# A change to a kernel

A Trainium2 kernel in Tile. Each change is traced through the code before it is run; then its result is given, and at the end why.

## The inputs

From the reference program:

~~~python
kernel_name = 'mk_prb_d1_jaxref_r4_a6d52a'
~~~

The reference program's inputs, by name, type and shape:

~~~text
L0_attn_x: float32 [1, 4096, 256]
L0_attn_Wq: float32 [256, 256]
L0_attn_bq: float32 [256]
L0_attn_Wk: float32 [256, 256]
L0_attn_bk: float32 [256]
L0_attn_Wv: float32 [256, 256]
L0_attn_bv: float32 [256]
L0_attn_Wo: float32 [256, 256]
L0_attn_bo: float32 [256]
L0_attn_gamma: float32 [256]
L0_attn_beta: float32 [256]
L0_attn_W1: float32 [256, 1024]
L0_attn_b1: float32 [1024]
L0_attn_W2: float32 [1024, 256]
L0_attn_b2: float32 [256]
L0_ffn_gate_w: float32 [8, 256]
L0_ffn_gate_b: float32 [8]
L0_ffn_up_w: float32 [8, 816, 256]
L0_ffn_up_b: float32 [8, 816]
L0_ffn_gp_w: float32 [8, 816, 256]
L0_ffn_gp_b: float32 [8, 816]
L0_ffn_down_w: float32 [8, 256, 816]
L0_ffn_down_b: float32 [8, 256]
~~~

## The kernel

This version passes the check below. Parts that the changes do not touch are left out, as marked.

~~~python
from contextlib import ExitStack
import concourse.bass as bass
import concourse.tile as tile
from concourse import mybir
from concourse.masks import make_identity
from concourse._compat import with_exitstack
F32 = mybir.dt.float32
F16 = mybir.dt.float16
I32 = mybir.dt.int32
AF = mybir.ActivationFunctionType
ALU = mybir.AluOpType
AX = mybir.AxisListType
ET = mybir.EngineType
PSUM = bass.MemoryType.PSUM
P = 128
S = 4096
D = 256
DC = D // P
H = 8
DH = D // H
WIN = 64
F1 = 1024
FC1 = F1 // P
E = 8
FE = 816
FCE = -(-FE // P)
REM = FE % P
REM_UP = P // 2
FM = FE - REM
FCM = FM // P
FCH = FCM // 2
NT = S // P
G = 512
NG = S // G
TG = G // P
B = 2 * P
TB = B // P
TILES = (2 * S - E) // P + E
PAIRS = 2 * S // B
SINGLES = TILES - PAIRS * TB
MOST = S // B
MAYBE_PAIRS = (PAIRS - 2, PAIRS - 1)
MAYBE_SINGLES = (0, 1, 2)
PAIR = [(u * TB, TB, u) for u in range(PAIRS)]
SINGLE = [(PAIRS * TB + k, 1, PAIRS + k) for k in range(SINGLES)]
UNITS = [u for u in PAIR if u[2] not in MAYBE_PAIRS]
for _n, _k in enumerate(k for k in range(SINGLES) if k not in MAYBE_SINGLES):
    UNITS.insert(4 * _n + 3, SINGLE[_k])
ALWAYS = len(UNITS)
MAYBE = [SINGLE[0], PAIR[PAIRS - 2], SINGLE[1], PAIR[PAIRS - 1], SINGLE[2]]
UNITS += MAYBE
BLOCKS = len(UNITS)
GW, UW, RW, BW = 0, DC * FM, 2 * DC * FM, 2 * DC * FM + DC * P
GU = BW + 2 * FCM + 1
DN = FCE * D
HQ = 4
AHEAD = 4
WARM = 40
EPS = 1e-5
MASKED = -1e30
LOWEST = -3e38
@with_exitstack
def block_kernel(ctx: ExitStack, tc: tile.TileContext, a: dict, out: bass.AP):
# ... lines 64 to 66 left out
    def pool(stack, name, side=left, bufs=1, **kw):
        return stack.enter_context(
            tc.tile_pool(name=name, bufs=bufs, side=side, reuse_waits="tile", **kw)
        )
# ... lines 71 to 74 left out
    dram = ctx.enter_context(tc.tile_pool(name="dram", bufs=1, space=bass.MemoryType.DRAM))
    psm = ctx.enter_context(tc.tile_pool(name="psm", bufs=7, space=PSUM))
    pso = ctx.enter_context(tc.tile_pool(name="pso", bufs=1, space=PSUM))
    xnd = dram.tile([S, D], F32, tag="xnd", name="xnd")
    x1d = dram.tile([S, D], F32, tag="x1d", name="x1d")
    done = dram.tile([TILES * P, D], F32, tag="done", name="done")
    def rows(table, at, n):
        return table[at * P : (at + n) * P, :].rearrange("(t p) d -> p t d", p=P)
    def bank(name):
        return psm.tile([P, G], F32, tag="bank", name=name)
    def halves(pb):
        return pb.rearrange("p (t n) -> p t n", t=2)
    ident = const.tile([P, P], F32, tag="ident", name="ident")
# ... lines 88 to 92 left out
    def column(name, n, where=const, queue=nc.sync):
        t = where.tile([P, n], F32, tag=name, name=name)
        queue.dma_start(out=t, in_=a[name])
        return t
    def row(name, n=D, where=const, queue=nc.sync):
        t = where.tile([P, n], F32, tag=name, name=name)
        queue.dma_start(out=t, in_=a[name].partition_broadcast(P))
        return t
    def matrix(where, name, n, chunks, queue=nc.sync):
        t = where.tile([P, chunks, n], F32, tag=name, name=name)
        queue.dma_start(out=t, in_=a[name].rearrange("(c p) n -> p c n", p=P))
        return t
    slot = const.tile([P, 2, NT], I32, tag="slot", name="slot")
    share = const.tile([P, 2, NT], F32, tag="share", name="share")
    expert = const.tile([P, BLOCKS], I32, tag="expert", name="expert")
    expert_then = const.tile([P, BLOCKS], I32, tag="expert_then", name="expert_then")
    token = const.tile([P, TILES], I32, tag="token", name="token")
    used = const.tile([P, len(MAYBE)], I32, tag="used", name="used")
    mv2 = const.tile([P, NT, 2], F32, tag="mv2", name="mv2")
    def bcast(ap, n, at):
        shape = list(ap.shape)
        shape.insert(at, n)
        return ap.unsqueeze(at).to_broadcast(shape)
    eps = const.tile([P, 1], F32, tag="eps", name="eps")
    nc.gpsimd.memset(eps, EPS)
    def root_of(mv, n, name):
        y = small.tile([P, n], F32, tag=f"y{n}", name=f"y_{name}")
        nc.scalar.activation(y, mv[:, :, 1], AF.Sqrt, bias=eps)
        return y
    def rstd_of(mv, y, n, name):
        nc.vector.reciprocal(y, y)
        yield
        t = small.tile([P, n], F32, tag=f"t{n}", name=f"t_{name}")
        nc.vector.tensor_tensor(t, y, y, ALU.mult)
        yield
        nc.vector.scalar_tensor_tensor(t, mv[:, :, 1], EPS, t, ALU.add, ALU.mult)
        yield
        nc.vector.tensor_scalar(t, t, -0.5, 1.5, ALU.mult, ALU.add)
        yield
        r = small.tile([P, n], F32, tag=f"r{n}", name=f"r_{name}")
        nc.vector.tensor_tensor(r, y, t, ALU.mult)
        yield r
    def moments(mv, x, name):
        st = small.tile([P, 6], F32, tag="st", name=f"st_{name}")
        nc.vector.bn_stats(st, x)
        nc.vector.bn_aggr(mv, st)
    def expert_of(b):
        column = UNITS[b][2]
        table = expert_then if b < 2 and gus else expert
        return table[0:1, column : column + 1]
    gus, downs = {}, {}
    other = {}
    def load_gu(b):
        e = nc.sync.value_load(expert_of(b), min_val=0, max_val=E - 1)
        w = other.get(b, wexp).tile([P, GU], F32, tag="wg", name=f"wg{b}")
        nc.sync.dma_start(
            out=w, in_=a["gate_up"][bass.ds(e, 1), :, :].rearrange("e p n -> p (e n)")
        )
        return w
    def load_down(b):
        e = nc.sync.value_load(expert_of(b), min_val=0, max_val=E - 1)
        w = other.get(b, wexp).tile([P, DN], F32, tag="wd", name=f"wd{b}")
        nc.sync.dma_start(out=w, in_=a["down"][bass.ds(e, 1), :, :].rearrange("e p n -> p (e n)"))
        return w
    att = ctx.enter_context(ExitStack())
    wqkv = pool(att, "wqkv", right)
    mask = wqkv.tile([P, 3, 2 * P], F32, tag="mask", name="mask")
    first_keys = wqkv.tile([P, P], F32, tag="first_keys", name="first_keys")
    second_keys = wqkv.tile([P, P], F32, tag="second_keys", name="second_keys")
    bqs = wqkv.tile([P, DC], F32, tag="bqs", name="bqs")
    xnT = wqkv.tile([P, DC, S + 2 * WIN], F32, tag="xnT", name="xnT")
# ... lines 164 to 167 left out
    def project(w, c, lo, n, name):
        pb = bank(f"{name}_{c}")
        for k in range(DC):
            nc.tensor.matmul(
                pb[:, 0:n],
                w[:, k, c * P : (c + 1) * P],
                xnT[:, k, lo : lo + n],
                start=(k == 0),
                stop=(k == DC - 1),
            )
        return pb
    def keys(g, c):
        list(keys_(g, c))
    def queries(g, c):
        list(queries_(g, c))
    def values(b, n, early):
        list(values_(b, n, early))
    def keys_(g, c):
        n = G if g < NG else P
        if g < NG and c == 0:
            kts[g] = kv.tile([P, DC, G + P], F32, tag="kt", name=f"kt{g}", bufs=AHEAD + 1)
        pb = project(Wk, c, g * G, n, f"k{g}")
        yield
        bias = bk[:, c : c + 1]
        if g < NG:
            nc.scalar.activation(kts[g][:, c, 0:G], pb, AF.Identity, bias=bias)
        if g > 0:
            nc.scalar.activation(kts[g - 1][:, c, G:], pb[:, 0:P], AF.Identity, bias=bias)
    def queries_(g, c):
        if c == 0:
            qts[g] = kv.tile([P, DC, G], F32, tag="qt", name=f"qt{g}", bufs=AHEAD)
        pb = project(Wq, c, WIN + g * G, G, f"q{g}")
        yield
        nc.scalar.activation(
            qts[g][:, c, :], pb, AF.Identity, bias=bqs[:, c : c + 1], scale=float(DH) ** -0.5
        )
    def values_(b, n, early):
        vt = kv.tile([P, n, D], F32, tag=f"vt{n}", name=f"vt{b}", bufs=2 * AHEAD + 2 if n == 2 else 1)
# ... lines 206 to 225 left out
            def keep(base, step, channel, m=mask[:, kind, :]):
                nc.gpsimd.affine_select(
                    out=m,
                    in_=m,
                    compare_op=ALU.is_ge,
                    fill=MASKED,
                    base=base,
                    pattern=[[step, 2 * P]],
                    channel_multiplier=channel,
                )
# ... lines 236 to 252 left out
    with ExitStack() as early:
        route = pool(early, "route")
        def cube(name, n=1):
            shape = [P, NT, E] if n == 1 else [P, n, NT, E]
            return route.tile(shape, F32, tag=name, name=name)
        def col(name, n=1):
            shape = [P, NT] if n == 1 else [P, n, NT]
            return route.tile(shape, F32, tag=name, name=name)
        warm = small.tile([P, 1], F32, tag="warm", name="warm")
        nc.scalar.activation(warm, eps, AF.Sqrt)
        def counted(name, pattern, base, channel, shape, dtype=F32):
            whole = route.tile([P] + shape, I32, tag=f"{name}_i", name=f"{name}_i")
            nc.gpsimd.iota(whole, pattern, base=base, channel_multiplier=channel)
            t = route.tile([P] + shape, dtype, tag=name, name=name)
            nc.gpsimd.tensor_copy(t, whole)
            return t
        idx = counted("idx", [[0, NT], [1, E]], -E, 0, [NT, E])
        PAD = NT // 2
        run = [
            route.tile([P, PAD + NT, E], F16, tag=f"run{k}", name=f"run{k}") for k in range(2)
# ... lines 273 to 275 left out
        below = route.tile([P, P], F16, tag="below", name="below")
        ones = route.tile([P, P], F16, tag="ones", name="ones")
# ... lines 278 to 289 left out
        ends = [
            route.tile([P, 2, E + E], F32, tag=f"ends{k}", name=f"ends{k}") for k in range(2)
# ... lines 292 to 294 left out
        QT = NT // 2
        once = {n: counted(f"once{n}", [[1, n]], 0, 0, [n], F16) for n in (P, TILES)}
        number = counted("number", [[P, NT]], -S // 2, 1, [NT], F16)
        pair_i = route.tile([P, BLOCKS + 1], I32, tag="pair_i", name="pair_i")
# ... lines 299 to 302 left out
        pair_no = route.tile([P, BLOCKS + 1], F32, tag="pair_no", name="pair_no")
# ... lines 304 to 306 left out
        with ExitStack() as ln:
            xin = pool(ln, "xin", bufs=4)
            mvs, xs, xns, roots, scales = {}, {}, {}, {}, {}
            def load(g):
                xs[g] = xin.tile([P, TG, D], F32, tag="x", name=f"x{g}")
                nc.sync.dma_start(out=xs[g], in_=rows(a["x"], g * TG, TG))
            def scaling(g):
                r = None
                for r in rstd_of(mvs[g], roots[g], TG, f"a{g}"):
                    yield
                shift = small.tile([P, TG], F32, tag="shift", name=f"shift{g}")
                nc.vector.scalar_tensor_tensor(
                    shift, mvs[g][:, :, 0], -1.0, r, ALU.mult, ALU.mult
                )
                scales[g] = (r, shift)
            def stats(g):
                pieces = scaling(g - 1) if g > 1 else iter(())
                if g < NG:
                    mvs[g] = small.tile([P, TG, 2], F32, tag="mv", name=f"mv{g}")
                    sts = small.tile([P, TG, 6], F32, tag="sts", name=f"sts{g}")
# ... lines 327 to 335 left out
            def root(g):
                roots[g] = root_of(mvs[g], TG, f"a{g}")
            def normal(g):
                r, shift = scales[g]
                xns[g] = xin.tile([P, TG, D], F32, tag="xn", name=f"xn{g}", bufs=3)
# ... lines 341 to 368 left out
            def logits(g):
# ... lines 370 to 381 left out
                lt = route.tile([P, P], F32, tag="lt", name=f"lt{g}", bufs=2)
                return lt
            def logits_by_token(g, lt):
                nc.tensor.transpose(pls[g][:, P : 2 * P], lt, ident)
            def add_bias(g):
                pl = pls.pop(g)
                nc.vector.tensor_tensor(
                    lg[:, g * TG : (g + 1) * TG, :],
                    pl[:, P : 2 * P].rearrange("p (t n) -> p t n", t=TG)[:, :, 0:E],
                    bcast(gate_b, TG, 1),
                    ALU.add,
                )
            def work():
                for g in range(AHEAD + 1):
                    for c in range(DC):
                        yield keys_(g, c)
                    if g == AHEAD:
                        break
                    for c in range(DC):
                        yield queries_(g, c)
                    if g == 0:
                        list(values_(0, 1, True))
                    for t in range(1, TG, 2):
                        yield values_(g * TG + t, 2, True)
            def deal(n):
                for _ in range(n):
                    list(next(todo))
# ... lines 409 to 465 left out
        def repeated(n):
            t = onehot.tile([P, n, QT], F16, tag=f"all{n}", name=f"all{n}", bufs=1)
            nc.gpsimd.tensor_copy(t, bcast(once[n], QT, 2))
            return t
        row_of, col_of = repeated(P), repeated(TILES)
        make_mask()
        reach = route.tile([P, 2, len(MAYBE)], F32, tag="reach", name="reach")
        for n, (first, tiles, _) in enumerate(MAYBE):
            nc.gpsimd.memset(reach[:, 0, n : n + 1], float(first))
            nc.gpsimd.memset(reach[:, 1, n : n + 1], float(TILES - (first + tiles - 1)))
        def wide(t):
            return bcast(t, E, 2)
        hots = route.tile([P, 2, NT, E], F16, tag="hots", name="hots")
        def largest(k, values):
            most = col(f"most{k}")
            nc.vector.tensor_reduce(most, values, AX.X, ALU.max)
            equal = cube("equal")
            nc.vector.tensor_tensor(equal, values, wide(most), ALU.is_equal)
            nc.vector.tensor_tensor(equal, equal, idx, ALU.mult)
            first = col("first")
            nc.vector.tensor_reduce(first, equal, AX.X, ALU.min)
            nc.vector.tensor_tensor(hots[:, k], idx, wide(first), ALU.is_equal)
            return most
# ... lines 489 to 494 left out
        step, at = 1, 0
# ... lines 496 to 516 left out
        counts = route.tile([P, 2, E], F32, tag="counts", name="counts")
        nc.vector.tensor_copy(counts, count[:, 0 : 2 * E].rearrange("p (k e) -> p k e", k=2))
        more = route.tile([P, 2, E, MOST], F32, tag="more", name="more")
# ... lines 520 to 524 left out
        odd = route.tile([P, E], F32, tag="odd", name="odd")
# ... lines 526 to 528 left out
        step, at = 1, 0
# ... lines 530 to 538 left out
        odds = route.tile([P, E + 1], F32, tag="odds", name="odds")
# ... lines 540 to 544 left out
        base = route.tile([P, E], F32, tag="base", name="base")
# ... lines 546 to 548 left out
        jump = route.tile([P, E], F32, tag="jump", name="jump")
# ... lines 550 to 561 left out
        part = route.tile([P, 2, 2, NT], I32, tag="part", name="part")
        nc.vector.tensor_scalar(part[:, 0], slot, P - 1, None, ALU.bitwise_and)
        nc.vector.tensor_scalar(part[:, 1], slot, 7, None, ALU.arith_shift_right)
        part_f = route.tile([P, 2, 2, NT], F16, tag="part_f", name="part_f")
# ... lines 566 to 568 left out
        def ended(name, numbers, n, ends_at):
            t = route.tile([P, n, E - 1], F32, tag=name, name=name)
            nc.vector.tensor_tensor(
                t, bcast(numbers, E - 1, 2), bcast(ends_at, n, 1), ALU.is_ge
            )
            return t
        def experts():
            expert_f = route.tile([P, BLOCKS], F32, tag="expert_f", name="expert_f")
            of_odd = route.tile([P, SINGLES], F32, tag="of_odd", name="of_odd")
            paired = route.tile([P, SINGLES], F32, tag="paired", name="paired")
# ... lines 579 to 600 left out
        for n in range(4):
            k, q = n // 2, slice(n % 2 * QT, (n % 2 + 1) * QT)
            in_row = onehot.tile([P, P, QT], F16, tag="in_row", name=f"in_row{n}")
# ... lines 604 to 607 left out
            in_col = onehot.tile([P, TILES, QT], F16, tag="in_col", name=f"in_col{n}")
# ... lines 609 to 630 left out
        for made in todo:
            list(made)
        paired_tiles = route.tile([P, 1], F32, tag="paired_tiles", name="paired_tiles")
        nc.vector.tensor_scalar(paired_tiles, pairs_to[:, E - 1 :], float(TB), None, ALU.mult)
        taken = route.tile([P, 2, len(MAYBE)], F32, tag="taken", name="taken")
# ... lines 636 to 651 left out
    def own(b, tag, shape, **kw):
        where = he
        if b >= ALWAYS:
            where, tag, kw = late, f"{tag}{b}", {}
        return where.tile(shape, F32, tag=tag, name=f"{tag}_{b}", **kw)
    def gather(b):
        x = own(b, "xs", [P, UNITS[b][1] if b >= ALWAYS else TB, D], bufs=3)
        at, n, _ = UNITS[b]
        for t in range(n):
            i = at + t
            nc.gpsimd.indirect_dma_start(
                out=x[:, t, :],
                out_offset=None,
                in_=xnd,
                in_offset=bass.IndirectOffsetOnAxis(ap=token[:, i : i + 1], axis=0),
            )
        return x
    def turned(b, x):
        pt = halves(bank(f"pts{b}"))
        n = UNITS[b][1]
        for c in range(DC):
            for t in range(n):
                nc.tensor.transpose(
                    pt[:, c, t * P : (t + 1) * P], x[:, t, c * P : (c + 1) * P], ident
                )
        xT = own(b, "xsT", [P, DC, n * P if b >= ALWAYS else B])
        nc.scalar.copy(xT[:, :, 0 : n * P], pt[:, :, 0 : n * P])
        return xT[:, :, 0 : n * P]
    def chunk_of(f, w, xT, hT, pb, gs):
        for k, at in enumerate((GW, UW)):
            for c in range(DC):
# ... lines 683 to 694 left out
        )
    def rest_of(w, xT, hT, pb, gs):
        for c in range(DC):
            lo = RW + c * P
# ... lines 699 to 701 left out
        g, u, at = slice(0, REM), slice(REM_UP, REM_UP + REM), BW + 2 * FCM
        nc.scalar.activation(gs[u, :], pb[g, 0, :], AF.Identity, bias=w[g, at : at + 1])
        for t in range(hT.shape[2] // P):
            to, cols = (u if t else g), slice(t * P, (t + 1) * P)
            nc.vector.scalar_tensor_tensor(
                hT[to, FCM, cols], pb[u, 0, cols], w[u, at : at + 1], gs[u, cols], ALU.add, ALU.mult
            )
    def glu(b, f, w, xT, hT):
        n = UNITS[b][1] * P
        pb = halves(bank(f"gu{b}_{f}"))[:, :, 0:n]
        gs = he.tile([P, B], F32, tag="gs", name=f"gs{b}_{f}", bufs=3)[:, 0:n]
        chunk_of(f, w, xT, hT, pb, gs)
    def glu_rest(b, w, xT, hT):
        n = UNITS[b][1] * P
        pb = halves(bank(f"gr{b}"))[:, :, 0:n]
        gs = he.tile([P, B], F32, tag="gs", name=f"gr{b}", bufs=3)[:, 0:n]
        rest_of(w, xT, hT, pb, gs)
    def silu(hT, lo, hi, on=slice(0, P)):
        nc.scalar.activation(hT[on, lo:hi, :], hT[on, lo:hi, :], AF.Silu)
    def silu_rest(hT):
        for t in range(hT.shape[2] // P):
            silu(hT[:, :, t * P : (t + 1) * P], FCM, FCE, slice(t * REM_UP, t * REM_UP + REM))
    def results_rest(pds, w, hT):
        for t, pd in enumerate(pds):
            half = slice(t * REM_UP, (t + 1) * REM_UP)
            nc.tensor.matmul(
                pd,
                hT[half, FCM, t * P : (t + 1) * P],
                w[half, FCM * D : FCE * D],
                start=True,
                stop=False,
            )
    def results(pds, w, hT):
        for t, pd in enumerate(pds):
            for f in range(FCM):
                nc.tensor.matmul(
                    pd,
                    hT[:, f, t * P : (t + 1) * P],
                    w[:, f * D : (f + 1) * D],
                    start=False,
                    stop=(f == FCM - 1),
                )
    def blocks_of_weights(w):
        return w[:, 0 : FCM * D].rearrange("p (m e h n) -> p e h m n", e=2, h=2, n=P)
    def blocks_of_hidden(hT):
        return hT[:, 0:FCM, :].rearrange("p (m e) (t n) -> p t e m n", e=2, n=P)
    def sums_of_down(b, w):
        ts = he.tile([P, 3, FCH, P], F32, tag="ts", name=f"ts{b}", bufs=1)
        t2, t3, t4 = (ts[:, k] for k in range(3))
        m = blocks_of_weights(w)
        b11, b12, b21, b22 = m[:, 0, 0], m[:, 0, 1], m[:, 1, 0], m[:, 1, 1]
        t1 = b12
        for out_, left_, right_ in ((t3, b22, b12), (t1, b12, b11), (t2, b22, t1), (t4, b21, t2)):
            nc.gpsimd.tensor_tensor(out_, left_, right_, ALU.subtract)
        return ts
    def sums_of_experts_hidden(b, hT):
        ss = he.tile([P, 2, FCH, P], F32, tag="ss", name=f"ss{b}", bufs=1)
        s1, s2 = (ss[:, k] for k in range(2))
        m = blocks_of_hidden(hT)
        a11, a12, a21, a22 = m[:, 0, 0], m[:, 0, 1], m[:, 1, 0], m[:, 1, 1]
        nc.vector.tensor_tensor(s1, a21, a22, ALU.add)
        nc.vector.tensor_tensor(s2, s1, a11, ALU.subtract)
        nc.vector.tensor_tensor(a21, a11, a21, ALU.subtract)
        return ss
    def results_of_pair(b, pds, w, hT, ss, ts):
        n, m = blocks_of_hidden(hT), blocks_of_weights(w)
        c1, c2 = slice(0, P), slice(P, D)
        def product(to, left, right, start=False, stop=True):
            for f in range(FCH):
                nc.tensor.matmul(
                    to,
                    left[:, f, :],
                    right[:, f, :],
                    start=(start and f == 0),
                    stop=(stop and f == FCH - 1),
                )
        shared = bank(f"sh{b}").rearrange("p (k n) -> p k n", n=P)
        product(pds[0][:, c1], n[:, 0, 1], m[:, 1, 0], stop=False)
        nc.vector.tensor_tensor(n[:, 0, 1], n[:, 0, 1], ss[:, 1], ALU.subtract)
        product(pds[1][:, c1], n[:, 1, 1], ts[:, 2])
        product(shared[:, 0], n[:, 0, 0], m[:, 0, 0], True)
        product(shared[:, 1], ss[:, 1], ts[:, 0], True)
        product(shared[:, 2], n[:, 1, 0], ts[:, 1], True)
        product(shared[:, 3], ss[:, 0], m[:, 0, 1], True)
        product(pds[0][:, c2], n[:, 0, 1], m[:, 1, 1])
        return shared
    def summed_of_pair(y, pds, shared):
        q = y.rearrange("p t (h n) -> p (t h) n", n=P)
        nc.scalar.copy(q, shared)
        yield
        nc.vector.tensor_tensor(q[:, 1], q[:, 0], q[:, 1], ALU.add)
        nc.vector.tensor_tensor(q[:, 2], q[:, 1], q[:, 2], ALU.add)
        both = q.rearrange("p (t h) n -> p h t n", h=2)
        nc.vector.tensor_tensor(both[:, 1], q[:, 1:3], bcast(q[:, 3], 2, 1), ALU.add)
        for t, pd in enumerate(pds):
            nc.vector.tensor_tensor(y[:, t, :], pd, y[:, t, :], ALU.add)
    def summed(y, pds):
        for t, pd in enumerate(pds):
            nc.vector.tensor_copy(y[:, t, :], pd)
    def down_rest(b, w, hT):
        pds = [bank(f"pe{b}_{t}")[:, 0:D] for t in range(UNITS[b][1])]
        results_rest(pds, w, hT)
        return pds
    def down(b, pds, w, hT, sums=(None, None)):
        at, n, _ = UNITS[b]
        y = he.tile([P, TB, D], F32, tag="y", name=f"y{b}")[:, 0:n, :]
        if sums[0]:
            shared = results_of_pair(b, pds, w, hT, *sums)
            yield from summed_of_pair(y, pds, shared)
        else:
            results(pds, w, hT)
            yield
            summed(y, pds)
        nc.sync.dma_start(out=rows(done, at, n), in_=y)
    def whole(b, w, wd, xT, hT, banks, gss, y):
        _, n, _ = UNITS[b]
        n_in = n * P
        for k, f in enumerate([FCM] + list(range(FCM))):
            pb = halves(banks[k % 3])[:, :, 0:n_in]
            gs = gss[k % 3][:, 0:n_in]
            if f == FCM:
                rest_of(w, xT, hT, pb, gs)
            else:
                chunk_of(f, w, xT, hT, pb, gs)
            if f == FCM:
                silu_rest(hT)
            elif f % 2:
                silu(hT, f - 1, f + 1)
        pds = [banks[k][:, 0:D] for k in (3, 1)[:n]]
        results_rest(pds, wd, hT)
        results(pds, wd, hT)
        summed(y, pds)
    def scores(i, hq):
        g = i // TG
        ps = [halves(bank(f"ps{i}_{hq}_{hh}")) for hh in range(HQ)]
        for j in range(2):
            lo = (i + j) % TG * P
            for hh in range(HQ):
                r = slice(hh * DH, (hh + 1) * DH)
                nc.tensor.matmul(
                    ps[hh][:, j, :],
                    qts[g][r, hq, lo : lo + P],
                    kts[g][r, hq, lo : lo + 2 * P],
                    start=True,
                    stop=True,
                )
        kinds = 0 if i == 0 else 1, 2 if i == NT - 2 else 1
        pr = sp.tile([P, HQ, 2, 2 * P], F32, tag="pr", name=f"pr{i}_{hq}", bufs=1)
        nm = sp.tile([P, 2, HQ], F32, tag="nm", name=f"nm{i}_{hq}")
        sums = sp.tile([P, 2, HQ], F32, tag="sums", name=f"sums{i}_{hq}")
        for hh in range(HQ):
            for j in range(2):
                nc.vector.tensor_tensor_reduce(
                    out=pr[:, hh, j, :],
                    in0=ps[hh][:, j, :],
                    in1=mask[:, kinds[j], :],
                    scale=-1.0,
                    scalar=-LOWEST,
                    op0=ALU.add,
                    op1=ALU.min,
                    accum_out=nm[:, j, hh : hh + 1],
                )
        return pr, nm, sums
    def exps(pr, nm, sums, lo, hi):
        for n in range(lo, hi):
            hh, j = n // 2, n % 2
            nc.scalar.activation(
                pr[:, hh, j, :],
                pr[:, hh, j, :],
                AF.Exp,
                bias=nm[:, j, hh : hh + 1],
                scale=-1.0,
                accum_out=sums[:, j, hh : hh + 1],
            )
    def merge(pr, hh):
        first, second = pr[:, hh, :, 0:P], pr[:, hh, :, P:]
        nc.gpsimd.tensor_tensor(first, first, second, ALU.add)
        nc.gpsimd.tensor_tensor(second, second, bcast(ident, 2, 1), ALU.mult)
    def apart(i, hq):
        xd = sp.tile([P, 2, P], F32, tag="xd", name=f"xd{i}_{hq}", bufs=1)
        of = slice(hq * P, (hq + 1) * P)
        for j in range(2):
            nc.gpsimd.tensor_tensor(
                xd[:, j, :], vts[i + j + 1][:, of], vts[i + j][:, of], ALU.subtract
            )
        return xd
    def scale(i, hq, pr, sums):
        rec = sp.tile([P, 2, HQ], F32, tag="rec", name=f"rec{i}_{hq}")
        nc.vector.reciprocal(rec, sums)
        first = pr[:, :, :, 0:P]
        nc.vector.tensor_tensor(
            first, first, bcast(rec.rearrange("p j h -> p h j"), P, 3), ALU.mult
        )
        return rec
    def scale_rest(i, hq, pr, rec, xd):
        same = sp.tile([P, 2, HQ], F32, tag="same", name=f"same{i}_{hq}")
        nc.vector.tensor_reduce(
            same.rearrange("p j h -> p h j"), pr[:, :, :, P:], AX.X, ALU.add
        )
        nc.vector.tensor_tensor(same, same, rec, ALU.mult)
        xh = xd.rearrange("p j (h d) -> p j h d", h=HQ)
        nc.gpsimd.tensor_tensor(xh, xh, bcast(same, DH, 3), ALU.mult)
    def flip(i, hq, j, pr):
        pb = bank(f"pT{i}_{hq}_{j}")
        for hh in range(HQ):
            nc.tensor.transpose(pb[:, hh * P : (hh + 1) * P], pr[:, hh, j, 0:P], ident)
        prT = [pr[:, :, j, k * P : (k + 1) * P] for k in range(2)]
        for t, m in zip(prT, (first_keys, second_keys)):
            nc.vector.tensor_tensor(
                t, pb.rearrange("p (h q) -> p h q", h=HQ), bcast(m, HQ, 1), ALU.mult
            )
        return prT
    def flip_rest(i, hq, xd):
        pb = halves(bank(f"pX{i}_{hq}"))
        for j in range(2):
            nc.tensor.transpose(pb[:, j, 0:P], xd[:, j, :], ident)
        added = sp.tile([P, 2, P], F32, tag="added", name=f"added{i}_{hq}", bufs=1)
        nc.scalar.activation(added, pb[:, :, 0:P], AF.Identity, bias=bv[:, hq : hq + 1])
        return added
    def weigh(i, hq, j, prT, po):
        for k in range(2):
            for hh in range(HQ):
                h = hq * HQ + hh
                nc.tensor.matmul(
                    po[hh * DH : (hh + 1) * DH, j, hq, :],
                    vts[i + j + k][:, h * DH : (h + 1) * DH],
                    prT[k][:, hh, :],
                    start=(k == 0),
                    stop=(k == 1),
                )
    def outputs(i, hq, po, oT, added):
        nc.vector.tensor_tensor(oT[:, :, hq, :], po[:, :, hq, :], added, ALU.add)
    def residual_load(i):
        res = sp.tile([P, 2, D], F32, tag="res", name=f"res{i}")
        nc.sync.dma_start(out=res, in_=rows(xnd, i, 2))
        return res
    def residual(i, res):
        nc.gpsimd.tensor_tensor(res, res, bcast(bo, 2, 1), ALU.add)
    def closing(i, oT, res):
        pw = halves(bank(f"wo{i}"))
        for j in range(2):
            for c in range(DC):
                nc.tensor.matmul(
                    pw[:, j, :], oT[:, j, c, :], Wo[:, c, :], start=(c == 0), stop=(c == DC - 1)
                )
        nc.vector.tensor_tensor(res, pw, res, ALU.add)
        for j in range(2):
            moments(mv2[:, i + j, :], res[:, j, :], f"b{i + j}")
        nc.sync.dma_start(out=rows(x1d, i, 2), in_=res)
    def second_loads(g):
        acc = accp.tile([P, TG, D], F32, tag="acc", name=f"acc{g}")
        x2 = accp.tile([P, TG, D], F32, tag="x2", name=f"x2_{g}", bufs=2)
        nc.sync.dma_start(out=x2, in_=rows(x1d, g * TG, TG))
        nc.sync.dma_start(out=acc, in_=rows(a["x"], g * TG, TG))
        return acc, x2
    def second_norm(g, x2):
        for t in range(TG):
            i = g * TG + t
            nc.scalar.activation(
                x2[:, t, :],
                x2[:, t, :],
                AF.Identity,
                bias=shift2[:, i : i + 1],
                scale=r2[:, i : i + 1],
            )
    def second_base(g, acc, x2):
        scaled = accp.tile([P, TG, D], F32, tag="scaled", name=f"scaled{g}", bufs=1)
        nc.vector.tensor_tensor(acc, acc, bcast(beta_b2, TG, 1), ALU.add)
        nc.vector.tensor_tensor(scaled, x2, bcast(gamma, TG, 1), ALU.mult)
        nc.vector.tensor_tensor(acc, acc, scaled, ALU.add)
    def turned2(g, x2):
        x2T = turns.tile([P, DC, G], F32, tag="x2T", name=f"x2T{g}")
        for c in range(DC):
            pt = bank(f"pt2_{g}_{c}")
            for t in range(TG):
                nc.tensor.transpose(
                    pt[:, t * P : (t + 1) * P], x2[:, t, c * P : (c + 1) * P], ident
                )
            nc.scalar.activation(
                x2T[:, c, :], pt, AF.Identity, bias=beta_c[:, c : c + 1], scale=gamma_c[:, c : c + 1]
            )
        return x2T
    def hidden(g, x2T):
        hT = hf.tile([P, FC1, G], F32, tag="hf", name=f"hf{g}")
# ... lines 986 to 997 left out
    FH = FC1 // 2
    F_LO, F_HI = slice(0, FH), slice(FH, FC1)
    C1, C2 = slice(0, P), slice(P, D)
    def sums_of_weights():
        b11, b12, b21, b22 = W2[:, F_LO, C1], W2[:, F_LO, C2], W2[:, F_HI, C1], W2[:, F_HI, C2]
        t1, t2, t3, t4 = (V2[:, k] for k in range(4))
        for out_, left_, right_ in ((t1, b12, b11), (t2, b22, t1), (t3, b22, b12), (t4, b21, t2)):
            nc.gpsimd.tensor_tensor(out_, left_, right_, ALU.subtract)
    def sums_of_hidden(g, hT):
        v = hf.tile([P, 4, FH, B], F32, tag="hv", name=f"hv{g}")
        a11, a12, a21, a22 = hT[:, F_LO, 0:B], hT[:, F_HI, 0:B], hT[:, F_LO, B:], hT[:, F_HI, B:]
        s1, s2, s3, s4 = (v[:, k] for k in range(4))
        nc.vector.tensor_tensor(s1, a21, a22, ALU.add)
        nc.vector.tensor_tensor(s2, s1, a11, ALU.subtract)
        yield v
        nc.vector.tensor_tensor(s3, a11, a21, ALU.subtract)
        nc.vector.tensor_tensor(s4, a12, s2, ALU.subtract)
        yield
        return v
    def picked(g):
        ys = []
        for i in range(g * TG, (g + 1) * TG):
            for k in range(2):
                y = got.tile([P, D], F32, tag="got", name=f"got{i}_{k}")
                nc.gpsimd.indirect_dma_start(
                    out=y,
                    out_offset=None,
                    in_=done,
                    in_offset=bass.IndirectOffsetOnAxis(ap=slot[:, k, i : i + 1], axis=0),
                )
                ys.append(y)
        return ys
    def combined(g, acc, ys):
        for n, y in enumerate(ys):
            t, k = n // 2, n % 2
            i = g * TG + t
            nc.vector.scalar_tensor_tensor(
                acc[:, t, :], y, share[:, k, i : i + 1], acc[:, t, :], ALU.mult, ALU.add
            )
    def second(g, acc, hT, v):
        t1, t2 = slice(0, 2), slice(2, 4)
        u = hf.tile([P, 2, P], F32, tag="u", name=f"u{g}")
        def product(n, left, right):
            pb = bank(f"s{g}_{n}").rearrange("p (t n) -> p t n", n=P)[:, 0:2]
            for t in range(2):
                for f in range(FH):
                    nc.tensor.matmul(
                        pb[:, t, :],
                        left[:, f, t * P : (t + 1) * P],
                        right[:, f, :],
                        start=(f == 0),
                        stop=(f == FH - 1),
                    )
            return pb
        def add(t, cols, pb):
            nc.vector.tensor_tensor(acc[:, t, cols], pb, acc[:, t, cols], ALU.add)
        p1 = product(1, hT[:, F_LO, 0:B], W2[:, F_LO, C1])
        nc.scalar.copy(u, p1)
        add(t1, C1, u)
        yield
        p2 = product(2, hT[:, F_HI, 0:B], W2[:, F_HI, C1])
        add(t1, C1, p2)
        yield
        p6 = product(6, v[:, 1], V2[:, 1])
        nc.vector.tensor_tensor(u, p6, u, ALU.add)
        add(t1, C2, u)
        yield
        p5 = product(5, v[:, 0], V2[:, 0])
        add(t1, C2, p5)
        add(t2, C2, p5)
        yield
        p7 = product(7, v[:, 2], V2[:, 2])
        nc.vector.tensor_tensor(u, p7, u, ALU.add)
        add(t2, C1, u)
        add(t2, C2, u)
        yield
        p3 = product(3, v[:, 3], W2[:, F_HI, C2])
        add(t1, C2, p3)
        yield
        p4 = product(4, hT[:, F_HI, B:], V2[:, 3])
        add(t2, C1, p4)
        yield
    def store(g, t, n, acc):
        nc.sync.dma_start(out=rows(out, g * TG + t, n), in_=acc[:, t : t + n, :])
    xs = {0: gather(0)}
    res = {0: residual_load(0)}
    nc.gpsimd.tensor_copy(expert_then, expert)
    downs[0], gus[1] = load_down(0), load_gu(1)
    xs[1] = gather(1)
    hTs = [he.tile([P, FCE, B], F32, tag=f"hT{k}", name=f"hT{k}", bufs=1) for k in range(2)]
    def not_of_rest():
        for hT in hTs:
            nc.gpsimd.tensor_tensor(
                hT[:, FCM, :],
                ident[:, REM : REM + 1].to_broadcast([P, B]),
                ident[:, REM_UP + REM : REM_UP + REM + 1].to_broadcast([P, B]),
                ALU.add,
            )
    xT = {}
    pos, oTs = {}, {}
    x2s = {}
    STEPS = NT
    flags = {}
    late_done = ctx.enter_context(ExitStack())
    def load_unit(b):
        if b < BLOCKS:
            with tc.If(flags[b] > 0):
                gus[b], downs[b] = load_gu(b), load_down(b)
    for b in range(ALWAYS):
        i, hq = b // 2 * 2, b % 2
        attends = b < STEPS
        hT = hTs[b % 2][:, :, 0 : UNITS[b][1] * P]
        def chunk(f):
            glu(b, f, gus[b], xT[b], hT)
        if 0 < b < ALWAYS - 2:
            xs[b + 2] = gather(b + 2)
        before = hTs[(b - 1) % 2][:, :, 0 : UNITS[b - 1][1] * P]
        if b == 0:
            xT[0] = turned(0, xs.pop(0))
        if attends:
            pr, nm, sums = scores(i, hq)
            xd = apart(i, hq)
        ts = ss = None
        if 0 < b < STEPS and UNITS[b - 1][1] > 1:
            ts = sums_of_down(b - 1, downs[b - 1])
        if 0 < b < STEPS:
            pds = down_rest(b - 1, downs[b - 1], before)
        if attends:
            exps(pr, nm, sums, 0, 3)
# ... lines 1127 to 1129 left out
        chunk(0)
        if b >= STEPS:
            pds = down_rest(b - 1, downs[b - 1], before)
            list(down(b - 1, pds, downs.pop(b - 1), before))
        if attends:
            exps(pr, nm, sums, 3, 6)
# ... lines 1136 to 1143 left out
        if hq == 0 and i - 2 in res:
            closing(i - 2, oTs.pop(i - 2), res.pop(i - 2))
            if i < STEPS:
                res[i] = residual_load(i)
                residual(i, res[i])
        made = iter(())
        if 0 < b < STEPS:
            made = down(b - 1, pds, downs.pop(b - 1), before, (ss, ts))
            next(made)
        if attends:
            rec = scale(i, hq, pr, sums)
            list(made)
            scale_rest(i, hq, pr, rec, xd)
        if b == 0:
            residual(0, res[0])
            xs[2] = gather(2)
        if b == STEPS:
            att.close()
            wf = pool(ctx, "wf", right)
            accp = pool(ctx, "accp", right, bufs=4)
            V2 = wf.tile([P, 4, FC1 // 2, P], F32, tag="V2", name="V2")
            W1, W2 = matrix(wf, "W1", F1, DC), matrix(wf, "W2", D, FC1)
            b1 = column("b1", FC1, wf)
            gamma, beta, b2 = (row(n, D, wf) for n in ("gamma", "beta", "b2"))
            gamma_c, beta_c = column("gamma_c", DC, wf), column("beta_c", DC, wf)
            beta_b2 = wf.tile([P, D], F32, tag="beta_b2", name="beta_b2")
            shift2 = wf.tile([P, NT], F32, tag="shift2", name="shift2")
            turns = pool(ctx, "turns", right, bufs=2)
            late = pool(late_done, "late", right)
            other.update({n: late for n in range(ALWAYS, BLOCKS, 3)})
            load_unit(ALWAYS)
            for n in range(ALWAYS, BLOCKS):
                xs[n] = gather(n)
            x2s = {n: second_loads(n) for n in range(2)}
        if b == STEPS + 1:
            sums_of_weights()
            *_, r2 = rstd_of(mv2, root_of(mv2, NT, "b"), NT, "b")
            nc.vector.scalar_tensor_tensor(shift2, mv2[:, :, 0], -1.0, r2, ALU.mult, ALU.mult)
            nc.vector.tensor_tensor(beta_b2, beta, b2, ALU.add)
        if b == ALWAYS - 1:
            load_unit(ALWAYS + 1)
        if b + 1 < ALWAYS:
            downs[b + 1] = load_down(b + 1)
        if b + 1 < ALWAYS:
            xT[b + 1] = turned(b + 1, xs.pop(b + 1))
        else:
            for n in range(ALWAYS, BLOCKS):
                xT[n] = turned(n, xs[n])
            for n in range(2):
                second_norm(n, x2s[n][1])
        g = b // TG
        if attends and g + AHEAD <= NG:
            ahead = g + AHEAD
# ... lines 1197 to 1207 left out
        if attends:
            if hq == 0:
                pos[i] = pso.tile([P, 2, DC, P], F32, tag="po", name=f"po{i}")
                oTs[i] = sp.tile([P, 2, DC, P], F32, tag="oT", name=f"oT{i}", bufs=1)
# ... lines 1212 to 1222 left out
        if attends:
            added = flip_rest(i, hq, xd)
        n = b - (ALWAYS - len(MAYBE))
        if n >= 0:
            flags[ALWAYS + n] = nc.values_load(used[0:1, n : n + 1], min_val=0, max_val=1)
        glu_rest(b, gus[b], xT[b], hT)
        silu(hT, 2, 4)
        silu_rest(hT)
        chunk(5)
        silu(hT, 4, FCM)
        if attends:
            for j, prT in enumerate((prT0, prT1)):
                weigh(i, hq, j, prT, pos[i])
            outputs(i, hq, pos[i], oTs[i], added)
        if b + 2 < ALWAYS:
            gus[b + 2] = load_gu(b + 2)
    x2Ts = {n: turned2(n, x2s[n][1]) for n in range(2)}
    for b in range(ALWAYS, BLOCKS):
        nc.gpsimd.memset(xs[b], 0.0)
    last = hTs[(ALWAYS - 1) % 2][:, :, 0 : UNITS[ALWAYS - 1][1] * P]
    pds = down_rest(ALWAYS - 1, downs[ALWAYS - 1], last)
    list(down(ALWAYS - 1, pds, downs.pop(ALWAYS - 1), last))
    load_unit(ALWAYS + 2)
    for b in range(ALWAYS, BLOCKS):
        at, n, _ = UNITS[b]
        banks = [bank(f"whole{b}_{k}") for k in range(4)]
        gss = [he.tile([P, B], F32, tag="gs", name=f"gs{b}_{k}", bufs=3) for k in range(3)]
        with tc.If(flags[b] > 0):
            whole(b, gus[b], downs[b], xT[b], hTs[b % 2][:, :, 0 : n * P], banks, gss, xs[b])
        load_unit(b + 3)
        nc.sync.dma_start(out=rows(done, at, n), in_=xs.pop(b))
    late_done.close()
    experts_done.close()
    hf = pool(ctx, "hf", right, bufs=2)
    got = pool(ctx, "got", right, bufs=8)
    second_base(0, *x2s[0])
    last = None
    def some(steps, n):
        for _ in range(n):
            next(steps, None)
    for g in range(NG):
        if g + 2 < NG:
            x2s[g + 2] = second_loads(g + 2)
        hT = hidden(g, x2Ts.pop(g))
        if g + 1 < NG:
            second_base(g + 1, *x2s[g + 1])
        if g > 0:
            acc = x2s.pop(g - 1)[0]
            combined(g - 1, acc, ys)
        if 0 < g < NG - 1:
            x2Ts[g + 1] = turned2(g + 1, x2s[g + 1][1])
        if g + 2 < NG:
            second_norm(g + 2, x2s[g + 2][1])
        ys = picked(g)
        outs = second(g - 1, acc, *last) if g > 0 else iter(())
        some(outs, 2)
        sums = sums_of_hidden(g, hT)
        last = hT, next(sums)
        some(outs, 2)
        some(sums, 1)
        some(outs, 3)
        if g > 0:
            store(g - 1, 0, TG, acc)
    acc = x2s.pop(NG - 1)[0]
    combined(NG - 1, acc, ys)
    outs = second(NG - 1, acc, *last)
    some(outs, 6)
    store(NG - 1, 0, 2, acc)
    some(outs, 1)
    store(NG - 1, 2, 2, acc)
def kernel(**inputs):
    import numpy as np
    import concourse.bacc as bacc
    from concourse.bass_utils import run_bass_kernel_spmd
    v = {k.replace("L0_attn_", "").replace("L0_ffn_", ""): np.asarray(x) for k, x in inputs.items()}
    def chunks(b, n):
        b = b.reshape(-1, n)
        b = np.pad(b, ((0, 0), (0, -n % P)))
        return b.reshape(-1, P).T
    def rows(m, n):
        m = np.pad(m, ((0, 0), (0, -m.shape[1] % P), (0, 0)))
        return m.reshape(E, -1, P, n).transpose(0, 2, 1, 3).reshape(E, P, -1)
    def rest(up, gate, behind=0.0):
        m = np.zeros((E, P, up.shape[-1]), np.float32)
        m[:, :REM] = gate[:, FM:]
        m[:, REM_UP : REM_UP + REM] = up[:, FM:]
        m[:, REM] = m[:, REM_UP + REM] = behind
        return m
    gate_up = np.concatenate(
        [
            rows(v["gp_w"][:, :FM].transpose(0, 2, 1), FM),
            rows(v["up_w"][:, :FM].transpose(0, 2, 1), FM),
            rows(rest(v["up_w"], v["gp_w"]).transpose(0, 2, 1), P),
            rows(v["gp_b"][:, :FM, None], 1),
            rows(v["up_b"][:, :FM, None], 1),
            rest(v["up_b"][:, :, None], v["gp_b"][:, :, None]),
        ],
        axis=2,
    )
    down = v["down_w"].transpose(0, 2, 1)
    down = np.concatenate(
        [
            rows(down[:, :FM], D),
            rest(down, down, v["down_b"]),
        ],
        axis=2,
    )
    laid = {
# ... lines 1331 to 1341 left out
        "gamma": v["gamma"],
        "beta": v["beta"],
        "gamma_c": chunks(v["gamma"], D),
        "beta_c": chunks(v["beta"], D),
        "b1": chunks(v["b1"], F1),
        "b2": v["b2"],
        "gate_w": np.pad(v["gate_w"].T, ((0, 0), (0, P // TG - E))),
        "gate_b": v["gate_b"],
        "gate_up": gate_up,
        "down": down,
    }
    nc = bacc.Bacc("TRN2", target_bir_lowering=False, num_devices=1)
    arrays, args = {}, {}
    for name, x in laid.items():
        x = np.ascontiguousarray(x)
        arrays[f"in_{name}"] = x
        args[name] = nc.dram_tensor(
            f"in_{name}", x.shape, mybir.dt.from_np(x.dtype), kind="ExternalInput"
        ).ap()
    out = nc.dram_tensor("out_0", (S, D), F32, kind="ExternalOutput").ap()
    with tile.TileContext(nc) as tc:
        block_kernel(tc, args, out)
    r = run_bass_kernel_spmd(nc, [arrays], core_ids=[0])
    return r.results[0]["out_0"].reshape(1, S, D)
~~~

## The check

Each version is built for the chip and then run in the instruction-level simulator with its race detector on. The run must end, and the outputs must be finite and agree with the reference within bounds. A version can fail by a data race, a semaphore race, a deadlock, NaN or inf, wrong values, a read of memory that it has not written, or a refusal by the build. The simulator fills memory that was never written with NaN and refuses most reads of bytes that still belong to an earlier tile. Tile gives a tile its slot at its first write; tiles of one tag take their slots in the order in which the code first writes them, while other ready work may be reordered; a deadlock over slots is found when the kernel is built.

## Change 1, to the kernel above

~~~diff
--- before.py
+++ after.py
@@ -813,7 +813,9 @@
             yield
             summed(y, pds)
         nc.sync.dma_start(out=rows(done, at, n), in_=y)
-    def whole(b, w, wd, xT, hT, banks, gss, y):
+    def whole_results(b, banks):
+        return [banks[k][:, 0:D] for k in (3, 1)[: UNITS[b][1]]]
+    def whole(b, w, wd, xT, hT, banks, gss):
         _, n, _ = UNITS[b]
         n_in = n * P
         for k, f in enumerate([FCM] + list(range(FCM))):
@@ -827,10 +829,14 @@
                 silu_rest(hT)
             elif f % 2:
                 silu(hT, f - 1, f + 1)
-        pds = [banks[k][:, 0:D] for k in (3, 1)[:n]]
+        pds = whole_results(b, banks)
         results_rest(pds, wd, hT)
         results(pds, wd, hT)
-        summed(y, pds)
+    def emptied(b, banks, y):
+        at, n, _ = UNITS[b]
+        summed(y, whole_results(b, banks))
+        nc.sync.dma_start(out=rows(done, at, n), in_=y)
+        yield
     def scores(i, hq):
         g = i // TG
         ps = [halves(bank(f"ps{i}_{hq}_{hh}")) for hh in range(HQ)]
@@ -948,12 +954,17 @@
         for j in range(2):
             moments(mv2[:, i + j, :], res[:, j, :], f"b{i + j}")
         nc.sync.dma_start(out=rows(x1d, i, 2), in_=res)
-    def second_loads(g):
-        acc = accp.tile([P, TG, D], F32, tag="acc", name=f"acc{g}")
+    def second_rows(g):
         x2 = accp.tile([P, TG, D], F32, tag="x2", name=f"x2_{g}", bufs=2)
         nc.sync.dma_start(out=x2, in_=rows(x1d, g * TG, TG))
+        return x2
+    def second_inputs(g):
+        acc = accp.tile([P, TG, D], F32, tag="acc", name=f"acc{g}")
         nc.sync.dma_start(out=acc, in_=rows(a["x"], g * TG, TG))
-        return acc, x2
+        return acc
+    def second_loads(g):
+        x2 = second_rows(g)
+        return second_inputs(g), x2
     def second_norm(g, x2):
         for t in range(TG):
             i = g * TG + t
@@ -1081,9 +1092,9 @@
         nc.sync.dma_start(out=rows(out, g * TG + t, n), in_=acc[:, t : t + n, :])
     xs = {0: gather(0)}
     res = {0: residual_load(0)}
+    xs[1] = gather(1)
     nc.gpsimd.tensor_copy(expert_then, expert)
     downs[0], gus[1] = load_down(0), load_gu(1)
-    xs[1] = gather(1)
     hTs = [he.tile([P, FCE, B], F32, tag=f"hT{k}", name=f"hT{k}", bufs=1) for k in range(2)]
     def not_of_rest():
         for hT in hTs:
@@ -1114,6 +1125,12 @@
         before = hTs[(b - 1) % 2][:, :, 0 : UNITS[b - 1][1] * P]
         if b == 0:
             xT[0] = turned(0, xs.pop(0))
+        if b == STEPS + 1:
+            *_, r2 = rstd_of(mv2, root_of(mv2, NT, "b"), NT, "b")
+            nc.vector.scalar_tensor_tensor(shift2, mv2[:, :, 0], -1.0, r2, ALU.mult, ALU.mult)
+            nc.vector.tensor_tensor(beta_b2, beta, b2, ALU.add)
+            for n in range(2):
+                second_norm(n, x2s[n][1])
         if attends:
             pr, nm, sums = scores(i, hq)
             xd = apart(i, hq)
@@ -1162,6 +1179,7 @@
             wf = pool(ctx, "wf", right)
             accp = pool(ctx, "accp", right, bufs=4)
             V2 = wf.tile([P, 4, FC1 // 2, P], F32, tag="V2", name="V2")
+            x2s = {n: second_rows(n) for n in range(2)}
             W1, W2 = matrix(wf, "W1", F1, DC), matrix(wf, "W2", D, FC1)
             b1 = column("b1", FC1, wf)
             gamma, beta, b2 = (row(n, D, wf) for n in ("gamma", "beta", "b2"))
@@ -1174,12 +1192,9 @@
             load_unit(ALWAYS)
             for n in range(ALWAYS, BLOCKS):
                 xs[n] = gather(n)
-            x2s = {n: second_loads(n) for n in range(2)}
+            x2s = {n: (second_inputs(n), x2) for n, x2 in x2s.items()}
         if b == STEPS + 1:
             sums_of_weights()
-            *_, r2 = rstd_of(mv2, root_of(mv2, NT, "b"), NT, "b")
-            nc.vector.scalar_tensor_tensor(shift2, mv2[:, :, 0], -1.0, r2, ALU.mult, ALU.mult)
-            nc.vector.tensor_tensor(beta_b2, beta, b2, ALU.add)
         if b == ALWAYS - 1:
             load_unit(ALWAYS + 1)
         if b + 1 < ALWAYS:
@@ -1189,8 +1204,6 @@
         else:
             for n in range(ALWAYS, BLOCKS):
                 xT[n] = turned(n, xs[n])
-            for n in range(2):
-                second_norm(n, x2s[n][1])
         g = b // TG
         if attends and g + AHEAD <= NG:
             ahead = g + AHEAD
@@ -1237,20 +1250,21 @@
         if b + 2 < ALWAYS:
             gus[b + 2] = load_gu(b + 2)
     x2Ts = {n: turned2(n, x2s[n][1]) for n in range(2)}
-    for b in range(ALWAYS, BLOCKS):
-        nc.gpsimd.memset(xs[b], 0.0)
     last = hTs[(ALWAYS - 1) % 2][:, :, 0 : UNITS[ALWAYS - 1][1] * P]
     pds = down_rest(ALWAYS - 1, downs[ALWAYS - 1], last)
-    list(down(ALWAYS - 1, pds, downs.pop(ALWAYS - 1), last))
+    made = down(ALWAYS - 1, pds, downs.pop(ALWAYS - 1), last)
+    next(made)
     load_unit(ALWAYS + 2)
     for b in range(ALWAYS, BLOCKS):
         at, n, _ = UNITS[b]
         banks = [bank(f"whole{b}_{k}") for k in range(4)]
         gss = [he.tile([P, B], F32, tag="gs", name=f"gs{b}_{k}", bufs=3) for k in range(3)]
         with tc.If(flags[b] > 0):
-            whole(b, gus[b], downs[b], xT[b], hTs[b % 2][:, :, 0 : n * P], banks, gss, xs[b])
+            whole(b, gus[b], downs[b], xT[b], hTs[b % 2][:, :, 0 : n * P], banks, gss)
+        list(made)
+        made = emptied(b, banks, xs.pop(b))
         load_unit(b + 3)
-        nc.sync.dma_start(out=rows(done, at, n), in_=xs.pop(b))
+    list(made)
     late_done.close()
     experts_done.close()
     hf = pool(ctx, "hf", right, bufs=2)
~~~

### Trace

1. The diff, hunk by hunk.
- Hunk 1: `whole_results` returns `banks[3]` and `banks[1]`, columns `0:D`; `whole` loses its `y` argument.
- Hunk 2: `summed(y, pds)` leaves `whole`; the new generator `emptied` holds that copy and the DMA to `done`.
- Hunk 3: `second_loads` splits into `second_rows` (tag `x2`, bufs 2) and `second_inputs` (tag `acc`, bufs 4).
- Hunk 4: `gather(1)` moves ahead of the `expert_then` copy on GpSimd.
- Hunk 5: `r2`, `shift2`, `beta_b2` and `second_norm(0..1)` move to the top of trip `STEPS + 1`.
- Hunk 6: the `x2` loads are issued before `W1`, `W2`.
- Hunks 7 and 8: the `acc` loads stay in place; the old copies of the moved code go.
- Hunk 9: the memsets of `xs[b]` go; the last `down` is split at its `yield`; each unit's evacuation runs through `list(made)` after the next unit's `tc.If`. Touches pool `psm` (tag `bank`, bufs 7), the `late` tiles and `done`.

2. Constants. `TILES = (8192 - 8) // 128 + 8 = 71`, `PAIRS = 32`, `SINGLES = 7`. `UNITS` has 30 pairs and 4 singles, so `ALWAYS = 34`, `BLOCKS = 39`, `STEPS = 32`. `STEPS + 1 = 33 = ALWAYS - 1`. The singles are inserted at 3, 7, 11 and 15, so unit 33 is a pair. Units 34 to 38 have `n` = 1, 2, 1, 2, 1 and `at` = 64, 60, 65, 62, 66.

3. Hunk 5: are the inputs written before the moved reads? `closing(i - 2, ...)` runs when `hq == 0 and i - 2 in res`; at b = 32, i = 32, so `closing(30)` writes the last columns 30 and 31 of `mv2`. `beta`, `b2` and the `x2s` tuples are made under `if b == STEPS`, also trip 32. The moved block is in trip 33, after all of these. `second_norm` works in place and still runs once for groups 0 and 1, since its old call is removed. The order `r2`, `shift2`, `second_norm` is kept, and Tile draws the waits.

4. Hunks 3, 6 and 7. `second_rows(0)` and `second_rows(1)` read `x1d` rows 0 to 1023, stored by `closing(0)` to `closing(6)` through the tracked tile `x1d`. Two tiles take the two `x2` slots. The tuple is still `(acc, x2)`, matching `x2s[n][1]` and `second_base(0, *x2s[0])`. Shapes are unchanged.

5. Hunk 4. `gather(1)` reads `token` and `xnd`, neither of which the copy into `expert_then` writes. `load_down(0)` and `load_gu(1)` still follow the copy they read.

6. Hunk 9, slots of tag `bank` entering the tail. `down_rest(33)` takes two banks, `pe33_0` and `pe33_1`. With `sums = (None, None)`, `down` runs `results(pds, w, hT)` and stops at `yield`; `summed(y, pds)` and the DMA are left for `list(made)`. Both banks therefore stay live past the `tc.If` of unit 34.

7. Which banks does `whole` write? `banks[k % 3]` covers 0, 1 and 2; `(3, 1)[:n]` adds bank 3, and reuses bank 1 when n = 2. All four are first written inside the `tc.If`, which is scheduled as one unit that nothing outside interleaves with.

8. Does the count fit in 7?
- b = 34: two `pe33` banks plus four is 6. `list(made)` then frees the `pe33` banks.
- b = 35: `emptied(34)` has not run. It reads `banks[3]` only; banks 0 to 2 of unit 34 were last touched in their own `tc.If`. One held plus four is 5.
- b = 36: banks 3 and 1 of unit 35 are held; 2 + 4 = 6.
- b = 37: 1 + 4 = 5. b = 38: 2 + 4 = 6. The final `list(made)` drains unit 38.

A tile's release depends on its own accessors, so a unit's four banks are not held as a group, and 8 is never asked for. The peak is 6 and no slot cycle forms.

9. Does unit 34 overwrite something the deferred half of `down(33)` reads? It reads only `pds` and `y33`. Unit 34 uses `hTs[0]`, unit 33 used `hTs[1]`. Unit 35 writes `hTs[1]` after the matmuls of `results`, which were traced at `next(made)`. The weights of unit 33 (`wexp`) are last read there too, so `load_unit(36)` waits on nothing deferred.

10. Order on the sync queue. `emptied` is a generator, so its DMA is traced at the next `list(made)`, after `load_unit(b + 3)` and the next `tc.If`. All five are drained before `late_done.close()`, so `xs[b]` is read while `late` is open. `picked` comes later and reads `done` through the tracked tile.

11. The removed memsets. Their duty was to define `xs[b]` when the flag is 0, and to wait for `turned(n, xs[n])`. The unconditional `gather(n)` in trip 32 already writes `xs[n]`, and the new `tensor_copy` into it gets its own write-after-read wait on the transposes. The SBUF side is defined.

12. The moved read: who writes `banks[3]` under the name `whole{b}_3` before `summed` reads it? The only writers are `results_rest` and `results`, called in `whole`, under `with tc.If(flags[b] > 0)`. `emptied` is traced outside that block and always runs. When the flag is 0, `nc.vector.tensor_copy(y[:, t, :], pd)` reads a PSUM slot this tile never wrote, whose bytes still belong to an earlier `bank` tile such as `gr33`, `pt2_*` or an earlier `whole`. The simulator refuses such a read.

13. Can all five flags be 1? The lines that compute `used` and `taken` are left out. The printed constants bound the matter. There are 8192 assignments. With p paired units and s single tiles, each expert contributes at most one odd tile, and the tile total 2p + s is at most 71. Needing all five units means needing both optional pairs and all three optional singles. The `reach` rows compare against `first` and against `TILES - (first + tiles - 1)`, which is 7, 6 and 5 for singles 64, 65 and 66: odd tiles fill from the end of the table. Single 64 is then needed as an odd tile only with at least 7 odd tiles, or as overflow when more than 64 tiles are paired.

14. Both extremes together. Seven odd tiles plus 64 paired tiles is exactly 71, the maximum, which needs nearly every expert to have a count just above a multiple of 128. An ordinary draw wastes about half a tile per expert, near 68 tiles. Such a draw leaves about three of the 71 tile places unused, and the four unconditional singles and 30 pairs absorb only what cannot be skipped. At least one flag is then expected to be 0, and the first such unit reaches step 12 at the following `list(made)`.

15. What follows the read. The copied bytes go to rows of `done` that no `slot` names for a skipped unit, so the output would be unaffected; the fault is the read itself, met before the dense stage starts.

16. Weighing. Steps 3 to 5 and 9 to 11 close on traced order, and step 8 shows the banks fit with one to spare, so a deadlock at build is unlikely. Step 12 holds on every schedule once any flag is 0, and steps 13 and 14 make that near certain for drawn inputs. The forecast is that the run stops at the `tensor_copy` in `emptied` of the first skipped unit, reading a PSUM bank that still holds another tile's data.

Verdict before the run: it reads memory that it has not written, or goes out of bounds (chance of passing: 14 in 100).

### Result

The version read memory that it had not written, or went out of bounds.

~~~text
RuntimeError: Attempt to read data for psum tensor whole34_3_8999 (id: 710) accessed memory that's potentially conflicting with
  - pt2_1_0_8944 (line 84, id: 703)
~~~

## Trying a fix

Step 12 found this fault: `whole34_3` is `banks[3]` of unit 34, read by the unconditional `summed` in `emptied`, and `pt2_1_0` is the `turned2` bank whose bytes that slot still holds. The repair writes `0:D` of each result bank outside the `tc.If`, before it.

~~~diff
--- before.py
+++ after.py
@@ -1260,4 +1260,6 @@
         banks = [bank(f"whole{b}_{k}") for k in range(4)]
         gss = [he.tile([P, B], F32, tag="gs", name=f"gs{b}_{k}", bufs=3) for k in range(3)]
+        for pd in whole_results(b, banks):
+            nc.vector.memset(pd, 0.0)
         with tc.If(flags[b] > 0):
             whole(b, gus[b], downs[b], xT[b], hTs[b % 2][:, :, 0 : n * P], banks, gss)
~~~

Each column that `emptied` reads is now written on both paths, as zeros when the flag is 0. When it is 1, the first matmul into each result bank has `start=True` and overwrites the zeros. Result banks take slots earlier, but the peak stays at two held plus four, 6 of 7. The remaining risk is slot ordering around the `tc.If` blocks or a fault in the moved evacuation that the first refusal hid. Chance of passing: 87 in 100.

The patched version passed the check.

The run confirms, in the simulator and not on a chip, that writing `0:D` of the result banks before the `tc.If` cures the fault; a skipped unit now stores zeros. The evacuation stays outside the flag as the change had it. Each memset runs whatever the flag and takes its bank slot before the block. The try's words on `start=True` hold for the matmuls of `results_rest`, the first that write results. In a unit of two tiles `banks[1]` first takes matmuls of `chunk_of`, whose flags are left out. The code shows no other place to mend.

## Why change 1 failed

The rule is the simulator's: it refuses most reads of bytes that still belong to an earlier tile, this `tensor_copy` among them. In the kernel before the change the copy stood inside `whole`, under the same flag as the matmuls that write its banks, so read and write were skipped together.

On a chip the copy would likely carry stale fp32 values into rows of `done` that no `slot` should name for a skipped unit, so probably only the checker objects; the lines computing `slot` and `used` are left out, so the code does not settle it.

The trace in hindsight. The forecast was right. Step 12 decided it, and its list of earlier owners included `pt2_*`. The arithmetic of step 14 holds for an ordinary draw: 8192 / 128 = 64 tiles plus half a tile for each of 8 experts is 68, and 71 − 68 = 3. Its conclusion does not follow: the 30 pairs and 4 singles that always run hold 64 tile places, and the three empty places may lie among those 4 singles, which run whether filled or not. A zero flag was therefore guessed, not derived, and "near certain" in step 16 overstates it. Step 14 weighs only seven odd tiles with 64 paired ones, and passes over the overflow of paired tiles that step 13 names as the other way to need single 64. Steps 13 to 15 rested on the left-out `used`, `taken` and `slot` lines. The failing run settles that unit 34 was skipped and that the seven `bank` slots gave no deadlock at build, as step 8 counted. The patched version passed, so the check found no second fault behind the first.

To carry over. When an evacuation is moved out of a `tc.If` block, check that every tile it reads has a writer on the path where the condition is false; a tile written only inside the block must be read under the same condition, or be written on the other path too before the read, for example once before the block.
